# A change to a kernel

A Trainium2 kernel in Tile. Each change is traced through the code before it is run; then its result is given, and at the end why.

## The inputs

The reference program's inputs, by name, type and shape:

~~~text
x: float32 [32, 64, 256]
ctx_2048: float32 [32, 64, 256]
mask_BxS2_bk0: bool [32, 64]
L0_attn_Wq: float32 [256, 256]
L0_attn_bq: float32 [256]
L0_attn_Wk: float32 [256, 64]
L0_attn_bk: float32 [64]
L0_attn_Wv: float32 [256, 64]
L0_attn_bv: float32 [64]
L0_attn_Wo: float32 [256, 256]
L0_attn_bo: float32 [256]
L0_attn_alpha: float32 [16]
L0_xattn_gamma: float32 []
L0_ffn_Wr: float32 [8, 256]
L0_ffn_Wg: float32 [8, 176, 256]
L0_ffn_Wu: float32 [8, 176, 256]
L0_ffn_Wd: float32 [8, 256, 176]
L0_ffn_Wsg: float32 [352, 256]
L0_ffn_Wsu: float32 [352, 256]
L0_ffn_Wsd: float32 [256, 352]
L1_attn_W_in: float32 [1288, 256]
L1_attn_conv_w: float32 [768, 4]
L1_attn_conv_b: float32 [768]
L1_attn_dt_bias: float32 [8]
L1_attn_A_log: float32 [8]
L1_attn_D: float32 [8]
L1_attn_norm_weight: float32 [512]
L1_attn_W_out: float32 [256, 512]
L1_xattn_norm_w: float32 [256]
L1_xattn_wq: float32 [256, 256]
L1_xattn_wk: float32 [256, 256]
L1_xattn_wv: float32 [256, 256]
L1_xattn_wo: float32 [256, 256]
L1_xattn_wg: float32 [256, 256]
L1_ffn_gate_w: float32 [8, 256]
L1_ffn_w1: float32 [704, 256]
L1_ffn_w3: float32 [704, 256]
L1_ffn_w2: float32 [256, 704]
L1_ffn_a1: float32 [8, 16, 256]
L1_ffn_b1: float32 [8, 704, 16]
L1_ffn_a3: float32 [8, 16, 256]
L1_ffn_b3: float32 [8, 704, 16]
L1_ffn_a2: float32 [8, 16, 704]
L1_ffn_b2: float32 [8, 256, 16]
~~~

## The kernel

This version passes the check below. Parts that the changes do not touch are left out, as marked.

~~~python
import math
from contextlib import ExitStack
import numpy as np
import concourse.bass as bass
import concourse.tile as tile
from concourse import mybir
from concourse._compat import with_exitstack
F32 = mybir.dt.float32
F32R = mybir.dt.float32r
U8 = mybir.dt.uint8
I32 = mybir.dt.int32
AF = mybir.ActivationFunctionType
ALU = mybir.AluOpType
AX = mybir.AxisListType
PSUM = bass.MemoryType.PSUM
DRAM = bass.MemoryType.DRAM
MUL, ADD, SUB, MAX, MIN = ALU.mult, ALU.add, ALU.subtract, ALU.max, ALU.min
P = 128
B, S, D = 32, 64, 256
NT = B * S // P
NB = 4
TPB = NT // NB
BT = TPB * P
NEG = -1.0e30
LN_EPS = 1e-5
E0, F0, FS0 = 8, 176, 352
EF = E0 * F0
FT = EF + FS0
NFC = (FT + P - 1) // P
F1 = 704
NF1 = (F1 + P - 1) // P
_OFF, C_W = {}, 0
for _n, _w in (
    ("cos", 16), ("sin", 8), ("nsin", 8), ("caus", 64), ("hm", 8), ("gm", 4), ("ones2", 32),
    ("tri", 64), ("after", P), ("id", P), ("lt", 64), ("selA", P), ("selB", P),
    ("mA", 1), ("mB", 1), ("jm", 4), ("two", P), ("ahead", 64), ("selb", P),
):
    _OFF[_n] = (C_W, C_W + _w)
    C_W += _w
def _bc(ap, axis, n):
    ap = ap.unsqueeze(axis)
    shape = list(ap.shape)
    shape[axis] = n
    return ap.to_broadcast(shape)
def _interleave(programs, width, lag=1):
    waiting, running, since = list(programs), [], lag
    while waiting or running:
        if waiting and len(running) < width and (since >= lag or not running):
            ready, g = waiting[0] if isinstance(waiting[0], tuple) else (None, waiting[0])
            if ready is None or ready():
                waiting.pop(0)
                running.append(g)
                since = 0
            else:
                assert running
        for g in list(running):
            if next(g, "end") == "end":
                running.remove(g)
        since += 1
def _after(ready, program):
    while not ready():
        yield
    yield from program
UPTO = 6
B1, W1, L1 = 2, 10, 3
L4, L5, W5 = 2, 2, 11
I5 = 9
A3, R3 = 4, 3
W2, L2, G2 = 4, 8, (4, 4)
@with_exitstack
def decoder_kernel(ctx: ExitStack, tc: tile.TileContext, a, out):
    nc = tc.nc
    mm = nc.tensor.matmul
    tt = nc.vector.tensor_tensor
    gtt = nc.gpsimd.tensor_tensor
    const = ctx.enter_context(tc.tile_pool(name="const", bufs=1))
    res = ctx.enter_context(tc.tile_pool(name="res", bufs=1))
    sm = ctx.enter_context(tc.tile_pool(name="sm", bufs=3))
    dram = ctx.enter_context(tc.tile_pool(name="dram", bufs=1, space=DRAM))
    banks = {}
    def use_psum(phase, name, **bufs):
        banks.clear()
        for tag, n in bufs.items():
            banks[tag] = phase.enter_context(
                tc.tile_pool(name=f"{name}{tag}", bufs=n, space=PSUM)
            )
    def ps1(name, tag="s"):
        return banks[tag].tile([P, 512], F32, tag=tag, name=name)
    def ps2(name, tag="d"):
        return banks[tag].tile([P, 2, 512], F32, tag=tag, name=name)
    def split(hi, lo, src, hi_engine=nc.gpsimd, lo_engine=nc.gpsimd):
        if hi_engine is nc.scalar:
            nc.scalar.copy(hi, src)
        else:
            hi_engine.tensor_copy(hi, src)
        lo_engine.tensor_tensor(lo, src, hi, SUB)
    def fetch(parts, src, stage, lo_engine=nc.gpsimd, scale=None):
        shape = list(src.shape)
        s = stage[0:shape[0], 0:int(np.prod(shape[1:]))]
        if len(shape) == 3:
            s = s.rearrange("p (k n) -> p k n", k=shape[1])
        nc.sync.dma_start(out=s, in_=src)
        if scale is not None:
            scale(s)
        split(*parts, s, nc.scalar, lo_engine)
    def mm3(o, terms, start=True, stop=True, again=False):
        n = len(terms)
        for k, ((lh, ll), (rh, rl)) in enumerate(terms):
            for f, (x, y) in enumerate(((ll, rh), (lh, rl), (lh, rh))):
                mm(
                    o, lhsT=x, rhs=y, start=start and k == 0 and f == 0,
                    stop=stop and k == n - 1 and f == 2, skip_group_check=again,
                )
    def use_table(name):
        tc.keep_in_program_order(nc.scalar.preload_act_table_set(name))
    def use_exp():
        use_table("natural_log_exp_and_others")
    def use_silu():
        use_table("silu_and_others")
    def rsqrt_of(dst, src, eps, scale=1.0):
        nc.scalar.activation(dst, src, AF.Ln, bias=eps, scale=scale)
        nc.scalar.activation(dst, dst, AF.Exp, scale=-0.5)
    use_exp()
    cst = const.tile([P, C_W], F32, name="cst")
    nc.sync.dma_start(out=cst, in_=a["consts"])
    K = {n: cst[:, lo:hi] for n, (lo, hi) in _OFF.items()}
    ident, hmask, tri = K["id"], K["hm"], K["tri"]
    def exact(pool, n):
        t = pool.tile([P, P], F32R, name=n + "r")
        nc.scalar.copy(t, K[n])
        return t
    def spread(name, w, pool):
        n = a[w].shape[0]
        t = pool.tile([P, n], F32, name=name)
        nc.sync.dma_start(out=t, in_=a[w].partition_broadcast(P))
        return t
    eps_ln = const.tile([P, 1], F32, name="eps_ln")
    nc.vector.memset(eps_ln, LN_EPS)
    eps_rms = const.tile([P, 1], F32, name="eps_rms")
    nc.vector.memset(eps_rms, 1e-6)
    ngamma = spread("gamma", "L0_gamma", const)
    nc.vector.tensor_scalar(ngamma, ngamma, -1.0, None, MUL)
    xt = [res.tile([P, D], F32, name=f"x{i}") for i in range(NT)]
    xTh = [res.tile([P, 2, BT], F32R, name=f"xTh{i}") for i in range(NB)]
    xTl = [res.tile([P, 2, BT], F32R, name=f"xTl{i}") for i in range(NB)]
    def xT_of(blk, k, s=slice(None)):
        return xTh[blk][:, k, s], xTl[blk][:, k, s]
    def halves(w, *idx):
        return w[0][idx], w[1][idx]
    def ln_stats(t, mv):
        st = sm.tile([P, 6], F32, name="ln_st")
        nc.vector.bn_stats(st, t)
        nc.vector.bn_aggr(mv, st)
    def ln_apply(i, t, mean, rstd):
        nc.vector.tensor_scalar(xt[i], t, mean, rstd, SUB, MUL)
    def transpose_x(i):
        blk, j = divmod(i, TPB)
        pt = ps1("pt_x")
        for k in range(2):
            nc.tensor.transpose(pt[:, k * P:(k + 1) * P], xt[i][:, k * P:(k + 1) * P], ident)
        yield
        v = pt[:, 0:2 * P].rearrange("p (k t) -> p k t", k=2)
        h = xTh[blk][:, :, j * P:(j + 1) * P]
        nc.scalar.copy(h, v)
        yield
        tt(xTl[blk][:, :, j * P:(j + 1) * P], v, h, SUB)
    def layernorm(i, t, transposed=True):
        mv = sm.tile([P, 2], F32, name="ln_mv")
        ln_stats(t, mv)
        yield
        rs = sm.tile([P, 1], F32, name="ln_rs")
        rsqrt_of(rs, mv[:, 1:2], eps_ln)
        yield
        ln_apply(i, t, mv[:, 0:1], rs)
        if transposed:
            yield
            yield from transpose_x(i)
    def rsqrt_newton(dst, v, n):
        half = sm.tile([P, n], I32, name="rq_half")
        nc.vector.tensor_scalar(half, v.bitcast(I32), 1, None, ALU.arith_shift_right)
        nc.vector.tensor_scalar(dst.bitcast(I32), half, -1.0, float(0x5F3759DF), MUL, ADD)
        u = sm.tile([P, n], F32, name="rq_u")
        for _ in range(3):
            nc.vector.scalar_tensor_tensor(u, dst, -0.5, dst, MUL, MUL)
            tt(u, u, v, MUL)
            nc.vector.scalar_tensor_tensor(dst, u, 1.5, dst, ADD, MUL)
    def layernorm_block(blk, ts, transposed=True):
        mv = sm.tile([P, TPB, 2], F32, name="ln_mv4")
# ... lines 189 to 191 left out
        rs = sm.tile([P, TPB], F32, name="ln_rs4")
        v = sm.tile([P, TPB], F32, name="ln_v4")
        nc.vector.tensor_scalar(v, mv[:, :, 1], LN_EPS, None, ADD)
        rsqrt_newton(rs, v, TPB)
        for j in range(TPB):
            ln_apply(blk * TPB + j, ts[j], mv[:, j, 0:1], rs[:, j:j + 1])
            yield
            if transposed:
                yield from transpose_x(blk * TPB + j)
    def ranks(pool, scratch, sc, n):
        gt, eq = scratch.rearrange("p (a n e j) -> a p n e j", a=2, e=8, j=8)
        of_j = _bc(sc, 2, 8)
        of_e = _bc(sc, 3, 8)
        tt(gt, of_j, of_e, ALU.is_gt)
        tt(eq, of_j, of_e, ALU.is_equal)
        tt(eq, eq, _bc(K["lt"].rearrange("p (e j) -> p e j", e=8), 1, n), MUL)
        tt(gt, gt, eq, ADD)
        rk = pool.tile([P, n, 8], F32, name="rk")
        nc.vector.tensor_reduce(rk, gt, AX.X, ADD)
        return rk
    def router_logits(pool, stage, blk, wr):
# ... lines 213 to 220 left out
        lg = pool.tile([P, TPB, 8], F32, name="lg")
# ... lines 222 to 224 left out
    def dump():
        for i in range(NT):
            nc.sync.dma_start(out=out[i * P:(i + 1) * P, :], in_=xt[i])
    NR = 3
    layer0 = ctx.enter_context(ExitStack())
    w2p = layer0.enter_context(tc.tile_pool(name="w2p", bufs=1))
    cps, cms, xss = [], [], []
    def init2():
        for n in range(NR):
            cps.append(w2p.tile([P, 4, 4, D], F32R, name=f"cp{n}"))
            cms.append(w2p.tile([P, 2, 4, 4, 32], F32, name=f"cm{n}"))
            xss.append(w2p.tile([P, 4, D], F32R, name=f"xs{n}"))
# ... lines 237 to 256 left out
    dcs = [dram.tile([P, 8, 3, D], F32, name=f"dc{n}") for n in range(2)]
    def stack_context(pool, n, dq):
        parts = [pool.tile([P, D], F32R, name=f"c{k}", bufs=1) for k in "hl"]
        fetch(
            parts,
            a["ctx"][n * 1024:(n + 1) * 1024, :]
            .rearrange("(p d) q -> p d q", d=8)[:, dq, :],
            pool.tile([P, D], F32, name="cn", bufs=1),
        )
        for c, v in enumerate((parts[0], parts[0], parts[1])):
            nc.sync.dma_start(out=dcs[n][:, dq, c, :], in_=v.bitcast(F32))
    def ctx2(i):
# ... lines 269 to 276 left out
        cT = w2p.tile([P, 2, P], F32, name="cT")
# ... lines 278 to 286 left out
    with ExitStack() as phase:
        w0p = phase.enter_context(tc.tile_pool(name="w0p", bufs=1))
        use_psum(phase, "p1", s=8)
        wk = phase.enter_context(tc.tile_pool(name="p1", bufs=B1))
        st = phase.enter_context(tc.tile_pool(name="st1", bufs=2))
        def stage():
            return st.tile([P, 512], F32, name="stg")
        def load_split(name, src, n, lo_engine):
            h = w0p.tile([P, 2, n], F32R, name=name + "h")
            lo = w0p.tile([P, 2, n], F32R, name=name + "l")
            for k in range(2):
                fetch((h[:, k], lo[:, k]), src[:, k, :], stage(), lo_engine)
            return h, lo
        def load_xT(blk, at, n, lo_engine):
            f = slice(at, at + n)
            parts = xTh[blk][:, :, f], xTl[blk][:, :, f]
            fetch(
                parts,
                a["xT"].rearrange("(k p) t -> p k t", p=P)[:, :, blk * BT + at:blk * BT + at + n],
                stage(), lo_engine,
            )
        def load_x(i):
            nc.sync.dma_start(out=xt[i], in_=a["x"][i * P:(i + 1) * P, :])
        wqkv = load_split("wqkv", a["L0_qkv"].rearrange("(k p) n -> p k n", p=P), 384, nc.vector)
        load_xT(0, 0, P, nc.vector)
        bias = w0p.tile([P, 640], F32R, name="bias")
# ... lines 313 to 321 left out
        caus = w0p.tile([P, 8, S], F32R, name="caus")
# ... lines 323 to 326 left out
        NV = 2 * (17 // L1 + 2)
        vbd = []
        for n in range(NV):
            t = w0p.tile([P, 2, 32], F32, name=f"vbd{n}")
            nc.gpsimd.memset(t, 0.0)
            vbd.append(t)
        def prepare():
            for i in range(2, TPB):
                load_x(i)
            yield
            for blk in range(1, NB):
                for at in range(0, BT, 2 * P):
                    load_xT(blk, at, 2 * P, nc.vector)
                for i in range(blk * TPB, (blk + 1) * TPB):
                    load_x(i)
# ... lines 342 to 353 left out
        def tile1(i):
# ... lines 355 to 371 left out
            sq = wk.tile([P, 20, 16], F32, name="sq", tag="scr")
            nc.scalar.activation(sq.rearrange("p h d -> p (h d)"), pq[:, 0:320], AF.Square)
            yield
            rn = sm.tile([P, 20], F32, name="rn")
# ... lines 376 to 384 left out
            qk = wk.tile([P, 20, 16], F32, name="qk")
            tt(qk, pq[:, 0:320].rearrange("p (h d) -> p h d", d=16), _bc(rn, 2, 16), MUL)
            yield
            ro = wk.tile([P, 20, 16], F32, name="ro")
            tt(ro, qk, _bc(K["cos"], 1, 20), MUL)
            cr = wk.tile([P, 20, 8, 2], F32, name="cr", tag="scr")
# ... lines 391 to 396 left out
            qx = wk.tile([P, 4, 2, 4, 16], F32R, name="qx")
            kx = wk.tile([P, 2, 2, 64], F32R, name="kx")
# ... lines 399 to 418 left out
            kT = wk.tile([P, 2 * P], F32, name="kT")
            nc.scalar.copy(kT, ptk[:, 0:2 * P])
            qT = wk.tile([P, 2, 4, S], F32R, name="qT")
# ... lines 422 to 426 left out
            kbd = wk.tile([P, 2, 2, 4, S], F32R, name="kbd")
# ... lines 428 to 434 left out
            for b in range(2):
                psc = ps1("psc")
                mm(psc, lhsT=idr, rhs=caus.rearrange("p h s -> p (h s)"), start=True, stop=False)
                for p in range(2):
                    for v in range(2):
                        mm(
                            psc[:, p * 256:(p + 1) * 256],
                            lhsT=qT[:, b, 2 * p:2 * p + 2, :].rearrange("p i q -> p (i q)"),
                            rhs=kbd[:, v, b].rearrange("p g s -> p (g s)"),
                            start=False, stop=v == 1 and p == 1,
                        )
                sc.append(psc.rearrange("p (h s) -> p h s", s=S))
            yield
            pr = wk.tile([P, 2, 8, S], F32, name="pr")
            mx = sm.tile([P, 2, 8], F32, name="mx")
# ... lines 450 to 456 left out
            for b in range(2):
                ppt.append(ps1("ppt"))
                for c in range(4):
                    nc.tensor.transpose(
# ... lines 461 to 465 left out
            prT = wk.tile([P, 2, 4, P], F32, name="prT")
# ... lines 467 to 482 left out
            R = wk.tile([P, 256], F32, name="R")
# ... lines 484 to 486 left out
            yf = wk.tile([P, 2, 2, S], F32, name="yf")
# ... lines 488 to 494 left out
            yh = wk.tile([P, 2, P], F32R, name="yh")
            yl = wk.tile([P, 2, P], F32R, name="yl")
# ... lines 497 to 506 left out
            t = wk.tile([P, D], F32, name="t")
            tt(t, po[:, 0:D], xt[i], ADD)
            yield from layernorm(i, t, transposed=False)
        _interleave([tile1(0), prepare()] + [tile1(i) for i in range(1, NT)], W1 + 1, L1)
    if UPTO == 1:
        return dump()
# ... lines 513 to 515 left out
    def size3(c):
        return min(P, FT - c * P)
    def both(pool, name, *shape):
        return [pool.tile([P, *shape], F32R, name=name + n) for n in "hl"]
    def load3(c, pool, stage):
        m = size3(c)
        f = slice(c * P, c * P + m)
        gu, wd = both(pool, f"gu{c}", 2, 2, m), both(pool, f"wd{c}", D)
        w3[c] = gu, wd
        for n, w in enumerate(("L0_g", "L0_u")):
            src = a[w].rearrange("(k p) n -> p k n", p=P)[:, :, f]
            fetch(halves(gu, slice(None), n), src, stage(), nc.vector)
            yield
        fetch(halves(wd, slice(0, m)), a["L0_d"][f, :], stage())
        yield
    def start3():
        w3e = layer3.enter_context(tc.tile_pool(name="w3e", bufs=1, side="right"))
        def stage():
            return w3e.tile([P, D], F32, name="stg3e", bufs=2)
        wr = both(w3e, "wr3", 2, 8)
        oh = w3e.tile([P, EF], F32R, name="oh")
        wT = [w3e.tile([P, BT], F32R, name=f"wT{blk}") for blk in range(NB)]
        wx = [w3e.tile([P, TPB, 64], F32R, name=f"wx{n}") for n in range(2)]
        e3.update(wr=wr, oh=oh, wT=wT, wx=wx, pool=w3e)
        for t in [oh] + wT + wx:
            nc.gpsimd.memset(t.bitcast(F32), 0.0)
            yield
        fetch(wr, a["L0_r"].rearrange("(k p) n -> p k n", p=P), stage())
        yield
        for n in range(0, EF, D):
            f = slice(n, min(n + D, EF))
            s = stage()[0:8, 0:f.stop - n]
            nc.sync.dma_start(out=s, in_=a["onehot"][:, f])
            for r in (0, 32):
                nc.scalar.copy(oh[r:r + 8, f], s)
            yield
        for c in range(EARLY3):
            yield from load3(c, w3e, stage)
    def scratch3():
        return e3["pool"].tile([P, BT], F32, name="scr3")
    def router3(wk, scratch, blk):
        lg = yield from router_logits(wk, scratch, blk, e3["wr"])
        mx = wk.tile([P, TPB], F32, name="rt_mx")
        nc.vector.tensor_reduce(mx, lg, AX.X, MAX)
        ex = wk.tile([P, TPB, 8], F32, name="rt_ex")
        tt(ex, lg, _bc(mx, 2, 8), SUB)
        yield
        nc.scalar.activation(ex, ex, AF.Exp)
        yield
        den = wk.tile([P, TPB], F32, name="rt_den")
        nc.vector.tensor_reduce(den, ex, AX.X, ADD)
        nc.vector.reciprocal(den, den)
        tt(ex, ex, _bc(den, 2, 8), MUL)
        rk = ranks(wk, scratch(), ex, TPB)
        sel = wk.tile([P, TPB, 8], F32, name="rt_sel")
        nc.vector.tensor_scalar(sel, rk, 1.5, None, ALU.is_lt)
        tt(ex, ex, sel, MUL)
        w = e3["wx"][blk % 2]
        split(w[:, :, 0:8], w[:, :, 32:40], ex)
        yield
        pw = ps1("pwT")
        for j in range(TPB):
            nc.tensor.transpose(pw[0:64, j * P:(j + 1) * P], w[:, j].bitcast(F32), ident)
        nc.scalar.copy(e3["wT"][blk][0:64], pw[0:64])
        yield
    with ExitStack() as phase:
        use_psum(phase, "p2", d=2, sS=2, sW=1, s=1)
        wk2 = phase.enter_context(tc.tile_pool(name="p2", bufs=2))
        isq = 1.0 / math.sqrt(8.0)
        done2, ln2 = set(), set()
        def tile2(i):
            assert i < NR or i - NR in done2
            cp, cm, xs = cps[i % NR], cms[i % NR], xss[i % NR]
            xhl = wk2.tile([P, 2, D], F32R, name="xhl")
            split(xhl[:, 0], xhl[:, 1], xt[i], nc.scalar)
            dx = dram.tile([P, 3, D], F32, name=f"dx{i}")
# ... lines 592 to 601 left out
            nm = wk2.tile([P, 2, 4, 4], F32, name="nm")
# ... lines 603 to 613 left out
                            AX.X, MAX, negate=True,
                        )
                    yield
            nmx = wk2.tile([P, 2, 4, 4, 2], F32R, name="nmx")
            split(nmx[:, :, :, :, 0], nmx[:, :, :, :, 1], nm)
            pm = ps1("pm")
            for c in range(2):
                nc.tensor.transpose(
                    pm[0:32, c * P:(c + 1) * P],
                    nmx[:, c].bitcast(F32).rearrange("p a j v -> p (a j v)"), ident,
                )
            ms = wk2.tile([32, D], F32, name="ms")
            nc.scalar.copy(ms, pm[0:32, 0:D])
            for g in range(4):
                nc.sync.dma_start(
                    out=xs[96:104, g, :].bitcast(F32), in_=ms[8 * g:8 * g + 8, :]
                )
            for _ in range(G2[1]):
                yield
            pw = ps1("pw", "sW")
            def weigh(es, j):
                for k in range(2):
                    for g in range(4):
                        mm(
                            pw[32 * g:32 * g + 32, j // 3 * D:(j // 3 + 1) * D],
                            lhsT=cm[:, k, g, j, :], rhs=es[g // 2][:, g % 2, k, :],
                            start=j % 3 == 0 and k == 0, stop=j >= 2 and k == 1,
                        )
            before = None
            for j in range(4):
                es = []
                for gg in range(2):
                    pT = ps2("pT")
                    for q in range(2):
                        g = 2 * gg + q
                        for k in range(2):
                            mm(
                                pT[:, q, k * D:(k + 1) * D],
                                lhsT=cp[:, g, j, k * P:(k + 1) * P], rhs=xs[:, g, :],
                                start=True, stop=True,
                            )
                    e = wk2.tile([P, 2, 2, D], F32, name="e", bufs=5)
                    nc.scalar.activation(
                        e.rearrange("p q k f -> p q (k f)"), pT, AF.Exp, scale=isq
                    )
                    es.append(e)
                    yield
                if before is not None:
                    weigh(*before)
                before = (es, j)
            weigh(*before)
            done2.add(i)
            if i + NR < NT:
                ctx2(i + NR)
            ab = wk2.tile([P, 2, D], F32, name="ab")
            nc.scalar.copy(ab.rearrange("p n q -> p (n q)"), pw)
            yield
            pD = ps1("pD")
            for n in range(2):
                mm(pD[:, 0:D], lhsT=K[("selA", "selB")[n]], rhs=ab[:, n], start=n == 0, stop=n == 1)
            rd = wk2.tile([P, D], F32, name="rd")
            nc.scalar.activation(rd, pD[:, 0:D], AF.Ln)
            nc.scalar.activation(rd, rd, AF.Exp, scale=-1.0)
            u = wk2.tile([P, D], F32, name="u2")
            tt(u, pD[:, 0:D], rd, MUL)
            nc.vector.scalar_tensor_tensor(rd, u, 2.0, rd, SUB, MUL)
            o = wk2.tile([P, D], F32, name="o2")
            gtt(o, ab[:, 1], K["mB"].to_broadcast([P, D]), MUL)
            nc.vector.scalar_tensor_tensor(o, ab[:, 0], K["mA"], o, MUL, ADD)
            yield
            gtt(o, o, rd, MUL)
            yield
            nc.vector.scalar_tensor_tensor(xt[i], o, ngamma, xt[i], MUL, ADD)
            yield from layernorm(i, xt[i])
            ln2.add(i)
        programs = [tile2(i) for i in range(NT)]
        programs.insert(A3, start3())
        for n, blk in enumerate(range(NB - 1)):
            at = min((blk + 1) * TPB + R3, NT + 1 + n)
            programs.insert(at, _after(
                lambda n=(blk + 1) * TPB: ln2 >= set(range(n)),
                router3(wk2, scratch3, blk),
            ))
        _interleave(programs, W2, L2)
    if UPTO <= 2:
        return dump()
    layer0.close()
    with ExitStack() as phase:
        w3p = phase.enter_context(tc.tile_pool(name="w3p", bufs=1))
        wk = phase.enter_context(tc.tile_pool(name="p3", bufs=2))
        use_psum(phase, "p3", d=2, sA=2, s=2)
        oh, wT = e3["oh"], e3["wT"]
        def stage():
            return wk.tile([P, D], F32, name="stg3", bufs=6)
        def rest3():
            for c in range(EARLY3, NFC):
                for _ in load3(c, w3p, stage):
                    pass
                yield
        def block3(blk):
            acc = [ps1("acc3", "sA") for _ in range(2)]
            late = []
            def down(c, m, h):
                for n in range(2):
                    f = slice(n * P, (n + 1) * P)
                    mm3(
                        acc[n], [(halves(w3[c][1], slice(0, m), f), h)],
                        start=c == 0, stop=c == NFC - 1,
                    )
            for c in range(NFC):
                m = min(P, FT - c * P)
                f = slice(c * P, c * P + m)
                pg = ps2("pg")
                for w in range(2):
                    mm3(pg[0:m, w, :], [
                        (halves(w3[c][0], slice(None), w, k), xT_of(blk, k)) for k in range(2)
                    ])
                routed = c * P < EF
                if routed:
                    pw = ps1("pwb")
                    mm(pw, lhsT=oh[:, f], rhs=wT[blk], start=True, stop=True)
                sg = wk.tile([P, BT], F32, name="sg")
                nc.scalar.activation(sg[0:m], pg[0:m, 0, :], AF.Silu)
                h = wk.tile([P, BT], F32, name="h", bufs=3)
                tt(h[0:m], pg[0:m, 1, :], sg[0:m], MUL)
                if routed:
                    tt(h[0:m], pw[0:m], h[0:m], MUL)
                hx = [wk.tile([P, BT], F32R, name=f"h{n}", bufs=3) for n in "hl"]
                split(hx[0][0:m], hx[1][0:m], h[0:m], nc.scalar)
                late.append((c, m, (hx[0][0:m], hx[1][0:m])))
                if len(late) > 2:
                    down(*late.pop(0))
                yield
            for u in late:
                down(*u)
            dT = wk.tile([P, 2, BT], F32, name="dT")
            for n in range(2):
                nc.scalar.copy(dT[:, n], acc[n])
            yield
            ts = []
            for j in range(TPB):
                pt = ps1("pt3")
                for n in range(2):
                    nc.tensor.transpose(
                        pt[:, n * P:(n + 1) * P], dT[:, n, j * P:(j + 1) * P], ident
                    )
                t = xt[blk * TPB + j]
                tt(t, pt[:, 0:D], t, ADD)
                ts.append(t)
                yield
            yield from layernorm_block(blk, ts)
        last = router3(wk, scratch3, NB - 1)
        for _ in range(3):
            next(last)
        use_silu()
        loads = rest3()
        next(loads)
        blocks = [block3(blk) for blk in range(NB)]
        def first_block():
            for _ in blocks[0]:
                next(loads, None)
                yield
        _interleave([first_block(), last] + blocks[1:], 3, NFC)
    layer3.close()
    if UPTO <= 3:
# ... lines 779 to 782 left out
    def size6(c):
        return min(P, F1 - c * P)
    def load6(c, pool, stage):
        m = size6(c)
# ... lines 787 to 801 left out
        yield
    e6, blocks4 = {}, []
    layer6 = ctx.enter_context(ExitStack())
    def start6():
        blocks4[-1].close()
        w6e = layer6.enter_context(tc.tile_pool(name="w6e", bufs=1, side="right"))
        def stage():
            return w6e.tile([P, D], F32, name="stg6e")
        wr6, a13 = both(w6e, "wr6", 2, 8), both(w6e, "a13", 2, 2, P)
        sel = w6e.tile([P, 5, P], F32R, name="sel6")
        rT = w6e.tile([P, BT], F32R, name="rT")
        rts = [w6e.tile([P, TPB, 32], F32R, name=f"rt6{n}") for n in range(2)]
        e6.update(wr=wr6, a13=a13, sel=sel, rT=rT, rts=rts)
        for t in rts:
            nc.gpsimd.memset(t.bitcast(F32), 0.0)
        fetch(wr6, a["L1_r"].rearrange("(k p) n -> p k n", p=P), stage())
        yield
        for n in range(2):
            src = a["L1_a13"][n].rearrange("(k p) n -> p k n", p=P)
            fetch(halves(a13, slice(None), n), src, stage())
            yield
        for n in range(5):
            s = stage()[:, 0:P]
            nc.sync.dma_start(out=s, in_=a["choices"][:, n * P:(n + 1) * P])
            nc.scalar.copy(sel[:, n], s)
            yield
        for c in range(EARLY6):
            yield from load6(c, w6e, stage)
    def router6(wk, stage, blk):
        lg = yield from router_logits(wk, stage, blk, e6["wr"])
        rt = e6["rts"][blk % 2]
        mx = sm.tile([P, TPB], F32, name="rt_mx")
        nc.vector.tensor_reduce(mx, lg, AX.X, MAX)
        ex = wk.tile([P, TPB, 8], F32, name="rt_ex")
        tt(ex, lg, _bc(mx, 2, 8), SUB)
        yield
        nc.scalar.activation(ex, ex, AF.Exp)
        rk = ranks(wk, stage(), lg, TPB)
        yield
        w = wk.tile([P, 2, TPB], F32, name="rt_w")
        for n in range(2):
            oh = rt[:, :, 8 * n:8 * n + 8]
            nc.vector.tensor_scalar(oh, rk, float(n), None, ALU.is_equal)
            g = wk.tile([P, TPB, 8], F32, name="rt_g")
            tt(g, ex, oh, MUL)
            nc.vector.tensor_reduce(w[:, n], g, AX.X, ADD)
        den = wk.tile([P, TPB], F32, name="rt_den")
        tt(den, w[:, 0], w[:, 1], ADD)
        nc.vector.reciprocal(den, den)
        tt(w, w, _bc(den, 1, 2), MUL)
        for n in range(2):
            split(rt[:, :, 16 + 2 * n], rt[:, :, 17 + 2 * n], w[:, n])
        for _ in range(4):
            yield
        pw = ps1("pwT6")
        for j in range(TPB):
            nc.tensor.transpose(pw[0:32, j * P:(j + 1) * P], rt[:, j].bitcast(F32), ident)
        nc.scalar.copy(e6["rT"][32 * blk:32 * blk + 32], pw[0:32])
        yield
    with ExitStack() as phase:
        w4p = phase.enter_context(tc.tile_pool(name="w4p", bufs=1))
        wk = phase.enter_context(tc.tile_pool(name="p4", bufs=2))
        blocks4 += [ExitStack() for _ in range(NB)]
        xbcs, szs = [None] * NB, [None] * NB
        for n in reversed(range(NB)):
            pool = blocks4[n].enter_context(tc.tile_pool(name=f"b4{n}", bufs=1, side="right"))
            xbcs[n] = pool.tile([P, 6, BT], F32, name=f"xbc{n}")
            szs[n] = pool.tile([P, TPB, 512], F32, name=f"sz{n}")
        use_psum(phase, "p4", s=8)
        def load_split4(pool, name, src, k, n, scale=None):
            h = pool.tile([P, k, n], F32R, name=name + "h")
            lo = pool.tile([P, k, n], F32R, name=name + "l")
            for kk in range(k):
                for at in range(0, n, 512):
                    f = slice(at, min(at + 512, n))
                    by = scale and (lambda s, kk=kk: scale(s, kk))
                    fetch(
                        (h[:, kk, f], lo[:, kk, f]), src[kk * P:(kk + 1) * P, f],
                        wk.tile([P, 512], F32, name="stg4", tag="cv", bufs=4), scale=by,
                    )
            return h, lo
        win = load_split4(w4p, "win", a["L1_in"], 2, 1288)
        convw = w4p.tile([P, 6, 5], F32, name="convw")
# ... lines 885 to 888 left out
        nw = w4p.tile([P, 4], F32, name="nw")
        nc.sync.dma_start(out=nw, in_=a["L1_nw"].rearrange("(k p) -> p k", p=P))
        def by_nw(s, k):
            nc.vector.tensor_scalar(s, s, nw[:, k:k + 1], None, MUL)
        wout = load_split4(w4p, "wout", a["L1_out"], 4, D, by_nw)
        after, idr = exact(w4p, "after"), exact(w4p, "id")
        ahead = w4p.tile([P, 8, S], F32R, name="ahead")
        nc.gpsimd.tensor_copy(ahead, _bc(K["ahead"], 1, 8))
        vs = w4p.tile([P, NT, 8], F32, name="dtv")
        dts = vs
        dax = [w4p.tile([P, NT, 8], F32R, name=f"da{n}") for n in "hl"]
        stage_of, used4, done4 = [0] * NB, set(), set()
        def stage():
            return wk.tile([P, BT], F32, name="scr", bufs=1)
        def in_project(blk):
            for c in range(6):
# ... lines 905 to 909 left out
                cv = wk.tile([P, 8, S], F32, name="cv", bufs=4)
# ... lines 911 to 958 left out
        def tile4(i):
# ... lines 960 to 962 left out
            ra = [wk.tile([P, 8, S], F32R, name=f"ra{n}", tag="cv", bufs=4) for n in "hl"]
# ... lines 964 to 976 left out
            xs = wk.tile([P, P], F32, name="xs4")
# ... lines 978 to 987 left out
            xdt = wk.tile([P, 4, 2, 64], F32, name="xdt")
# ... lines 989 to 993 left out
            seg = wk.tile([P, 8, S], F32, name="seg")
            nc.scalar.activation(seg, pc.rearrange("p (h l) -> p h l", h=8), AF.Exp)
            xsk = wk.tile([P, 4, 2, 64], F32, name="xsk")
# ... lines 997 to 1013 left out
            y = wk.tile([P, 512], F32, name="y4")
# ... lines 1015 to 1019 left out
            ms = sm.tile([P, 4], F32, name="ms4")
# ... lines 1021 to 1034 left out
            yT = [wk.tile([P, 4, P], F32R, name=f"yT{n}") for n in "hl"]
# ... lines 1036 to 1045 left out
            t = wk.tile([P, D], F32, name="t4")
            tt(t, po[:, 0:D], xt[i], ADD)
            yield from layernorm(i, t)
            done4.add(i)
        w5, blocks, done5 = {}, {}, set()
        def weights5():
            nx = w4p.tile([P, 2], F32, name="nx")
            nc.sync.dma_start(out=nx, in_=a["L1_nx"].rearrange("(k p) -> p k", p=P))
            flat = [w.rearrange("p k n -> p (k n)") for w in win]
            def by_nx(s):
                for k in range(2):
                    nc.vector.tensor_scalar(s[:, k], s[:, k], nx[:, k:k + 1], None, MUL)
            for n, name in enumerate("kqvog"):
                w5[name] = [
                    w[:, n * 512:(n + 1) * 512].rearrange("p (k n) -> p k n", k=2) for w in flat
                ]
                fetch(
                    w5[name], a[f"L1_{name}"].rearrange("(k p) n -> p k n", p=P),
                    xbcs[0][:, n], nc.vector, by_nx if name in "gq" else None,
                )
                yield
        def start5():
            for n in range(NB - 1):
                blocks4[n].close()
            pool = phase.enter_context(tc.tile_pool(name="p5", bufs=2))
            w5["pool"] = pool
            mk = stage()[:, 0:NT * S // 4].bitcast(I32).rearrange("p (i s) -> p i s", i=NT)
            by_b = a["mask"].rearrange("(i b) s -> b i s", b=2)
            for b in range(2):
                nc.sync.dma_start(out=mk[64 * b:64 * b + 64], in_=by_b[b].partition_broadcast(64))
            mf = pool.tile([P, NT, S], F32, name="mf", tag="kT5")
            nc.vector.tensor_copy(mf, mk.bitcast(U8))
            anyk = pool.tile([P, NT], F32, name="anyk", bufs=1)
            nc.vector.tensor_reduce(anyk, mf, AX.X, MAX)
            mrow = pool.tile([P, NT, S], F32R, name="mrow", bufs=1)
# ... lines 1081 to 1088 left out
            for n in range(9):
                t = pool.tile([P, 8, 32], F32, name=f"vbd5{n}", bufs=1)
                nc.gpsimd.memset(t, 0.0)
                vbd.append(t)
        def project5(blk):
            cT = [w5["pool"].tile([P, 2, BT], F32R, name=f"cT{n}") for n in "hl"]
            qT = w5["pool"].tile([P, 2, BT], F32, name="qT5")
            kT = w5["pool"].tile([P, 2, BT], F32, name="kT5")
# ... lines 1097 to 1101 left out
            yield
            assert done4 >= set(range((blk + 1) * TPB))
            for dst, w, src in ((kT, w5["k"], cT), (qT, w5["q"], (xTh[blk], xTl[blk]))):
                for c in range(2):
# ... lines 1106 to 1115 left out
        def tile5(i):
# ... lines 1117 to 1124 left out
            rx = sm.tile([P, 4], F32, name="rx", bufs=10)
            nc.scalar.activation(stage()[:, 0:D], xt[i], AF.Square, accum_out=rx[:, 0:1])
            kbd = w5["pool"].tile([P, 2, 2, 8, S], F32, name="kbd5")
# ... lines 1128 to 1134 left out
            yield
            vb = [vbd[(2 * i + b) % len(vbd)] for b in range(2)]
            for b in range(2):
                for h in range(2):
# ... lines 1139 to 1150 left out
            for c in range(2):
                psc.append(ps1("psc5"))
                mm(psc[c], lhsT=w5["selb"], rhs=_bc(w5["mrow"][:, i, :], 1, 8), start=True, stop=False)
                for b in range(2):
# ... lines 1155 to 1161 left out
            pr = [wk.tile([P, 8, S], F32, name="pr5", tag=t) for t in ("seg", "xdt")]
            mx = sm.tile([P, 2, 8], F32, name="mx")
# ... lines 1164 to 1172 left out
            for c in range(2):
                ppt.append(ps1("ppt5"))
                for n in range(4):
                    nc.tensor.transpose(
# ... lines 1177 to 1180 left out
            prT = [wk.tile([P, 4, P], F32, name="prT5", tag=t) for t in ("xsk", "y4")]
# ... lines 1182 to 1185 left out
            for c in range(2):
                for b in range(2):
                    for n in range(4):
                        o = c * P + 64 * b
                        mm(
                            pav[32 * n:32 * n + 32, o:o + 64],
                            lhsT=vb[b][:, 4 * c + n, :], rhs=prT[c][:, n, 64 * b:64 * b + 64],
                            start=True, stop=True,
                        )
                for n in range(4):
                    mm(
                        pav[32 * n:32 * n + 32, (2 + c) * P:(3 + c) * P],
                        lhsT=K["ones2"], rhs=prT[c][:, n, :], start=True, stop=True,
                    )
            yield
            R = wk.tile([P, 512], F32, name="R5", tag="cv", bufs=4)[:, 0:2 * P]
            nc.scalar.activation(R, pav[:, 2 * P:4 * P], AF.Ln)
            nc.scalar.activation(R, R, AF.Exp, scale=-1.0)
            yield
            yf = wk.tile([P, 4, P], F32, name="yf5", tag="cv", bufs=4)[:, 0:2]
            flat = "p c t -> p (c t)"
            tt(yf.rearrange(flat), pav[:, 0:2 * P], R, MUL)
            yield
            yx = [wk.tile([P, 4, P], F32R, name=f"y5{n}", tag=f"yT{n}")[:, 0:2] for n in "hl"]
            nc.scalar.copy(yx[0], yf)
            yield
            gtt(yx[1], yf, yx[0], SUB)
            yield
            s = slice(j * P, (j + 1) * P)
            pg = ps1("pg5")
            mm3(pg[:, 0:D], [
                (xT_of(blk, k, s), halves(w5["g"], slice(None), k)) for k in range(2)
            ])
            yield
            gate = wk.tile([P, 512], F32, name="gate", tag="cv", bufs=4)[:, 0:D]
            nc.vector.tensor_scalar(gate, pg[:, 0:D], rx[:, 3:4], 87.0, MUL, MIN)
            yield
            nc.scalar.activation(gate, gate, AF.Exp)
            nc.scalar.activation(gate, gate, AF.Ln, bias=1.0)
            nc.scalar.activation(gate, gate, AF.Exp, scale=-1.0)
            po = ps1("po5")
            mm3(po[:, 0:D], [
                (halves(yx, slice(None), k), halves(w5["o"], slice(None), k)) for k in range(2)
            ])
            yield
            t = wk.tile([P, D], F32, name="t5", tag="t4")
            nc.vector.scalar_tensor_tensor(
                t, po[:, 0:D], w5["anyk"][:, i:i + 1], gate, MUL, MUL
            )
            tt(t, t, xt[i], ADD)
            yield from layernorm(i, t)
            done5.add(i)
        def at_block(blk, c):
            return lambda: stage_of[blk] >= c
        def first(done, n):
            return lambda: done >= set(range(n))
        _interleave([in_project(0)] + [
            (at_block(blk - 1, 4), in_project(blk)) for blk in range(1, NB)
        ], 2)
        use_exp()
        nc.scalar.activation(na, na, AF.Exp)
        nc.vector.tensor_scalar(na, na, -1.0, None, MUL)
        steps(0, 2)
        steps(2, NT)
        programs = [tile4(i) for i in range(NT)]
        programs.insert(I5, (first(used4, TPB), weights5()))
        programs.append((first(used4, 3 * TPB), start5()))
        programs.append(project5(0))
        for blk in range(NB):
            programs.append((lambda blk=blk: blk in blocks, tile5(blk * TPB)))
            if blk + 1 < NB:
                programs.append((first(done4, (blk + 2) * TPB), project5(blk + 1)))
            if blk == 0:
                programs.append((first(used4, NT), start6()))
            programs += [tile5(i) for i in range(blk * TPB + 1, (blk + 1) * TPB)]
            if blk:
                programs.append(_after(first(done5, blk * TPB), router6(wk, stage, blk - 1)))
        _interleave(programs, W5, L5)
    if UPTO <= 5:
        return dump()
    with ExitStack() as phase:
        w6p = phase.enter_context(tc.tile_pool(name="w6p", bufs=1))
        wk = phase.enter_context(tc.tile_pool(name="p6", bufs=2))
        use_psum(phase, "p6", d=2, sA=2, s=2)
        def stage():
            return wk.tile([P, D], F32, name="stg6")
        def chosen(blk, n):
            q = slice(32 * blk, 32 * blk + 32)
            p = ps1("pch")
            mm(p, lhsT=e6["sel"][q, n, :], rhs=e6["rT"][q], start=True, stop=True)
            return p
        def prologue6(blk, got):
            xa = wk.tile([P, 2, BT], F32, name="xa", bufs=1)
            for n in range(2):
                p = ps1("pxa")
                mm3(p, [(halves(e6["a13"], slice(None), n, k), xT_of(blk, k)) for k in range(2)])
                nc.scalar.mul(xa[:, n], p, 2.0)
                yield
            for name, which in (("xm1", OH1), ("xm21", OH21)):
                p = chosen(blk, which)
                got[name] = [wk.tile([P, 2, BT], F32R, name=name + n) for n in "hl"]
                for n in range(2):
                    xm = wk.tile([P, BT], F32, name="xm", bufs=1)
                    tt(xm, p, xa[:, n], MUL)
                    split(got[name][0][:, n], got[name][1][:, n], xm, nc.scalar)
                    yield
            for name, which in (("cw1", CW1), ("cw2", CW2)):
                p = chosen(blk, which)
                got[name] = wk.tile([P, BT], F32, name=name)
                nc.scalar.copy(got[name], p)
                yield
        def block6(blk, got):
            pa2 = [ps1("pa2", "sA") for _ in range(2)]
            acc = wk.tile([P, NF1, BT], F32, name="acc", bufs=1)
            ph, gx = {}, {}
            def A(c, n):
                m, (w13, b13, _, _) = size6(c), w6[c]
                if n == 0:
                    ph[c] = ps2("ph")
                o = ph[c][0:m, n, :]
                mm3(o, [
                    (halves(w13, slice(None), n, k), xT_of(blk, k)) for k in range(2)
                ] + [(halves(b13, slice(None), n), halves(got["xm1"], slice(None), n))])
            def C(c):
                m, (w13, b13, _, _) = size6(c), w6[c]
                for n in range(2):
                    mm3(ph[c][0:m, n, :], [
                        (halves(b13, slice(None), n), halves(got["xm21"], slice(None), n))
                    ], start=False, again=True)
            def act(c, n):
                m = size6(c)
                sg = wk.tile([P, BT], F32, name="sg6")
                nc.scalar.activation(sg[0:m], ph[c][0:m, 0, :], AF.Silu)
                g = acc[0:m, c] if n == 0 else wk.tile([P, BT], F32, name="g6", bufs=1)[0:m]
                tt(sg[0:m], ph[c][0:m, 1, :], sg[0:m], MUL)
                tt(g, sg[0:m], got[("cw1", "cw2")[n]][0:m], MUL)
                x = [wk.tile([P, BT], F32R, name=f"g6{k}{n}") for k in "hl"]
                split(x[0][0:m], x[1][0:m], g, nc.scalar)
                gx[c, n] = x[0][0:m], x[1][0:m]
                if n:
                    tt(acc[0:m, c], acc[0:m, c], g, ADD)
            def E(c):
                m = size6(c)
                for n in range(2):
                    mm3(
                        pa2[n], [(halves(w6[c][2], slice(0, m)), gx.pop((c, n)))],
                        start=c == 0, stop=c == NF1 - 1,
                    )
            for c in range(NF1 + 2):
                if c < NF1:
                    A(c, 0)
                if 0 < c <= NF1:
                    C(c - 1)
# ... lines 1339 to 1348 left out
            for n, which in enumerate((OH1, OH2)):
                p = chosen(blk, which)
                r = wk.tile([P, BT], F32, name="lr", tag="sg6")
                nc.scalar.mul(r, p, 2.0)
                tt(r, pa2[n], r, MUL)
                low.append(r)
            lr = wk.tile([P, BT], F32, name="g6", bufs=1)
            tt(lr, low[0], low[1], ADD)
            lx = [wk.tile([P, BT], F32R, name=f"g6{k}0") for k in "hl"]
            split(*lx, lr, nc.scalar)
            po = [ps1("po6", "sA") for _ in range(2)]
            for c in range(NF1):
                m = size6(c)
                x = [wk.tile([P, BT], F32R, name=f"g6{k}1") for k in "hl"]
# ... lines 1363 to 1373 left out
            dT = wk.tile([P, 2, BT], F32, name="xa", bufs=1)
# ... lines 1375 to 1378 left out
            for j in range(TPB):
# ... lines 1380 to 1385 left out
                tt(t, pt[:, 0:D], t, ADD)
                ts.append(t)
                yield
            yield from layernorm_block(blk, ts, transposed=False)
            for i in range(blk * TPB, (blk + 1) * TPB):
                nc.sync.dma_start(out=out[i * P:(i + 1) * P, :], in_=xt[i])
        got = [{} for _ in range(NB)]
        last = router6(wk, lambda: wk.tile([P, BT], F32, name="sg6"), NB - 1)
        for n, _ in enumerate(prologue6(0, got[0])):
            if n < 4:
                next(last)
        use_silu()
        b2 = both(w6p, "b2", D)
        def rest6():
            for c in range(EARLY6, NF1):
                for _ in load6(c, w6p, stage):
                    pass
                yield
            fetch(b2, a["L1_b2"], stage())
        loads = rest6()
        next(loads)
        before = None
        for blk in range(NB):
            main = block6(blk, got[blk])
            programs = [main]
            if blk == 0:
                programs = [loads, main, last]
            if blk + 1 < NB:
                programs.append(prologue6(blk + 1, got[blk + 1]))
            _interleave(programs, 3)
def _consts():
    c = np.zeros((P, C_W), np.float32)
    def put(name, v):
        lo, hi = _OFF[name]
        c[:, lo:hi] = v
# ... lines 1421 to 1449 left out
def _choices():
    r, m = np.arange(32)[:, None], np.arange(P)[None, :]
    first, second = r == m // 16, r == 8 + m // 16
    own = [first, second, second.astype(np.float32) - first]
    own += [np.broadcast_to(r // 2 == n, (32, P)) for n in (8, 9)]
    return np.tile(np.concatenate(own, axis=1).astype(np.float32), (4, 1))
# ... lines 1456 to 1494 left out
def kernel(**inputs):
    import concourse.bacc as bacc
    from concourse.bass_utils import run_bass_kernel_spmd
    arrays = _arrays({k: np.asarray(v) for k, v in inputs.items()})
    nc = bacc.Bacc("TRN2", target_bir_lowering=False, num_devices=1)
    a = {
        n: nc.dram_tensor(f"in_{n}", v.shape, mybir.dt.from_np(v.dtype), kind="ExternalInput").ap()
        for n, v in arrays.items()
    }
    out = nc.dram_tensor("out_0", (B * S, D), F32, kind="ExternalOutput").ap()
# ... lines 1505 to 1509 left out
~~~

## The check

Each version is built for the chip and then run in the instruction-level simulator with its race detector on. The run must end, and the outputs must be finite and agree with the reference within bounds. A version can fail by a data race, a semaphore race, a deadlock, NaN or inf, wrong values, a read of memory that it has not written, or a refusal by the build. The simulator fills memory that was never written with NaN and refuses most reads of bytes that still belong to an earlier tile. Tile gives a tile its slot at its first write; tiles of one tag take their slots in the order in which the code first writes them, while other ready work may be reordered; a deadlock over slots is found when the kernel is built.

## Change 1, to the kernel above

~~~diff
--- before.py
+++ after.py
@@ -42,25 +42,26 @@
     shape = list(ap.shape)
     shape[axis] = n
     return ap.to_broadcast(shape)
-def _interleave(programs, width, lag=1):
-    waiting, running, since = list(programs), [], lag
-    while waiting or running:
+def _interleave(programs, width, lag=1, aside=()):
+    waiting, running, since, aside = list(programs), [], lag, list(aside)
+    beside = []
+    while waiting or running or aside or beside:
         if waiting and len(running) < width and (since >= lag or not running):
             ready, g = waiting[0] if isinstance(waiting[0], tuple) else (None, waiting[0])
             if ready is None or ready():
                 waiting.pop(0)
                 running.append(g)
                 since = 0
-            else:
-                assert running
-        for g in list(running):
-            if next(g, "end") == "end":
-                running.remove(g)
+        for x in list(aside):
+            if x[0]():
+                aside.remove(x)
+                beside.append(x[1])
+        assert running or beside
+        for some in running, beside:
+            for g in list(some):
+                if next(g, "end") == "end":
+                    some.remove(g)
         since += 1
-def _after(ready, program):
-    while not ready():
-        yield
-    yield from program
 UPTO = 6
 B1, W1, L1 = 2, 10, 3
 L4, L5, W5 = 2, 2, 11
@@ -686,15 +687,14 @@
             nc.vector.scalar_tensor_tensor(xt[i], o, ngamma, xt[i], MUL, ADD)
             yield from layernorm(i, xt[i])
             ln2.add(i)
-        programs = [tile2(i) for i in range(NT)]
-        programs.insert(A3, start3())
-        for n, blk in enumerate(range(NB - 1)):
-            at = min((blk + 1) * TPB + R3, NT + 1 + n)
-            programs.insert(at, _after(
+        _interleave([tile2(i) for i in range(NT)], W2, L2, [
+            (lambda: len(ln2) >= A3, start3())
+        ] + [
+            (
                 lambda n=(blk + 1) * TPB: ln2 >= set(range(n)),
                 router3(wk2, scratch3, blk),
-            ))
-        _interleave(programs, W2, L2)
+            ) for blk in range(NB - 1)
+        ])
     if UPTO <= 2:
         return dump()
     layer0.close()
@@ -1258,9 +1258,12 @@
             if blk == 0:
                 programs.append((first(used4, NT), start6()))
             programs += [tile5(i) for i in range(blk * TPB + 1, (blk + 1) * TPB)]
-            if blk:
-                programs.append(_after(first(done5, blk * TPB), router6(wk, stage, blk - 1)))
-        _interleave(programs, W5, L5)
+        _interleave(programs, W5, L5, [
+            (
+                lambda n=(blk + 1) * TPB: e6 and done5 >= set(range(n)),
+                router6(wk, stage, blk),
+            ) for blk in range(NB - 1)
+        ])
     if UPTO <= 5:
         return dump()
     with ExitStack() as phase:
~~~

### Trace

1. The diff, hunk by hunk.
 - `_interleave` gains `aside`, a list of (condition, generator). A ready entry moves to `beside`, outside `width`. Each round advances `running` first, then `beside`. The assertion becomes `running or beside`, and `_after` is deleted.
 - Phase 2: `start3()` leaves the ordinary list at index A3 = 4 and becomes an aside with condition `len(ln2) >= 4`. `router3` for blocks 0 to 2 becomes asides with `ln2 >= set(range(n))`, n = 4, 8, 12. Buffers concerned: `wr3`, `oh`, `wT*`, `wx*`, `stg3e`, `scr3`, PSUM tag `s`.
 - Phases 4/5: `router6` for blocks 0 to 2 becomes asides with `e6 and done5 >= ...`. Buffers: `wr6`, `rt6*`, `rT`, `scr`, PSUM tag `s`.

2. The new loop. Can it stop early or assert? In the first round `since = lag` and `running` is empty, so the first program enters and `running` is non-empty. At the end of phase 2, all sixteen tiles are in `ln2`, so every remaining aside passes its condition before the assertion is evaluated. The rounds terminate, and `lambda n=...` binds n by default argument, so late binding does no harm. In the printed lines `_after` had only the two users that the diff replaces.

3. When does `start3` begin now? `ln2.add(i)` is the last line of `tile2(i)`. The tiles enter in order with lag 8 and all have the same printed yields, so `ln2` fills as 0, 1, 2, 3. Some lines of tile2 are left out, but even if the fill were out of order, the router's condition needs at least four members, so `start3` starts no later than router3(0). With in-order finishing, tile2(3) ends in round r, and in round r+1 both `len(ln2) >= 4` and `ln2 >= {0,1,2,3}` are true. The loop `for x in list(aside)` appends `start3()` and then `router3(0)` to `beside` in that same round.

4. Does `e3["wr"]` exist at the router's first advance? `start3` is advanced first, and its first step reaches `e3.update(wr=wr, ...)` and one memset before it yields. So the router finds every key and no KeyError arises. The keys name tiles, though, and whether their bytes are written is a separate question.

5. `start3` by hand, one step a round. `for t in [oh] + wT + wx` has 1 + 4 + 2 = 7 trips, each ending in `yield`:
 - step 1: memset `oh`
 - steps 2 to 5: memset wT0, wT1, wT2, wT3
 - step 6: memset wx0
 - step 7: memset wx1
 - step 8: `fetch(wr, a["L0_r"]...)`, the first write of `wr`
 - steps 9 to 14: the one-hot columns, since EF = 1408 and D = 256 give six trips, then the early weights.

6. router3(0) by hand. `router_logits` is partly left out, so its number of yields, y, needs a bound. The printed phase 3 code gives one: `for _ in range(3): next(last)` precedes `use_silu()`, and router3's Exp must be emitted under the exp table set, because the Trainium skill's ScalarE page says that a function missing from the active set gives wrong results, and that loads are placed per set. The Exp sits after y yields plus the yield following `tt(ex, lg, ...)`, so it is emitted in step y + 2. Having it emitted by step 3 requires y <= 1. This is an inference from the intended ordering of the table loads, not from the missing lines. It puts the logits, which need `wr`, in step 1 or 2, since `nc.vector.tensor_reduce(mx, lg, AX.X, MAX)` stands in step y + 1 <= 2.

7. Is `wr` written before that read? With both generators starting in the same round, router step 2 coincides with `start3` step 2, the memset of wT0. The fetch into `wr` is emitted only in step 8. The logit matmuls are therefore emitted about six rounds ahead of the first write of `wr3h` and `wr3l`. Tile's dependencies follow code order, so the later fetch is not a producer for the earlier read; at most it is ordered behind it. The operand has no prior writer at all.

8. Would a larger y close it? It would take y of at least 7 to delay the matmuls to step 8, where `start3` runs first within the round. That contradicts the three advances of `last` in step 6. The suspicion stays open as a fault.

9. A second look at the same pair, not depending on `wr`. The router writes `split(w[:, :, 0:8], w[:, :, 32:40], ex)` in step y + 3, which is 4 with y = 1, and transposes all of `w[:, j]`, 64 columns, in step 5. `for t in [oh] + wT + wx` clears wx0 only in step 6. With y = 1, columns 8:32 and 40:64 then have no writer before `nc.tensor.transpose(pw[0:64, ...], w[:, j]...)`. The later memset also lands after the split, but with y = 1 its zeros do not reach this transpose. The result goes into `wT[0][0:64]`, whose memset was in step 2, so that destination is not the issue. With y = 1 this is a further read of unwritten bytes.

10. Did the old order hide this? There `start3` stood at index 4 of the programs, ahead of tile2(4), and router3(0) at min(4 + 3, 17) = 7. The router then entered after two further ordinary programs behind `start3`, with at least L2 = 8 rounds between entries: 24 rounds or more after `start3`. Its step 8 was long past. The gap came from list position, and neither new condition tests that `start3` has reached its fetch.

11. Blocks 1 and 2: router3(1) waits for eight tiles. Another four tile2 entries at lag 8 put that far beyond step 14, so `wr` and wx1 are filled by then. Only block 0 is exposed.

12. PSUM tag `s` in phase 2 has one buffer, and the routers no longer count toward width 4. Each user writes its bank and reads it from ACT or DVE. An extra interleaved user makes a later first write on TensorE wait for the earlier reads. Printed router3 code emits the `pwT` transposes and their copy in one step, so no cycle shows. The logits' lines are left out.

13. Phase 5. Does router6 repeat the fault? `start6` emits `for t in rts: memset` and `fetch(wr6, ...)` before its first yield, and `e6` becomes non-empty within that same step. A router6 admitted through `e6 and ...` is advanced only after that, so `wr6` and both `rt6` tiles have writers. `rT` is written by slices of 32 partitions, one slice a block, and read in phase 6. This place closes.

14. Weighing. The first fault met is block 0's router in phase 2: it consumes `wr3` before any write, and with y = 1 then also wx0 columns before their memset. Both follow from emission order rather than timing, so any schedule meets them. NaN would be the consequence, but the access itself is refused or flagged first as unwritten memory. The remaining doubt is whether the builder itself stops on a tile read before it has a slot. The forecast is a read of memory never written.

Verdict before the run: it reads memory that it has not written, or goes out of bounds (chance of passing: 4 in 100).

### Result

The version read memory that it had not written, or went out of bounds.

~~~text
RuntimeError: Attempt to read data for sbuf tensor wr3l_3487 (id: 571) accessed memory that's potentially conflicting with
  - pr_2108 (line 449, id: 401)
~~~

## Trying a fix

Step 7 found it: `wr3l_3487` (id 571) is `wr`'s low half, read by router3(0) before its fetch; its bytes still belong to phase 1's `pr_2108` (line 449, id 401). Admission must follow `start3`'s fetch, hence also step 9's `wx` memsets; publishing `e3` there supplies both.

~~~diff
--- before.py
+++ after.py
@@ -538,9 +538,9 @@
         wT = [w3e.tile([P, BT], F32R, name=f"wT{blk}") for blk in range(NB)]
         wx = [w3e.tile([P, TPB, 64], F32R, name=f"wx{n}") for n in range(2)]
-        e3.update(wr=wr, oh=oh, wT=wT, wx=wx, pool=w3e)
         for t in [oh] + wT + wx:
             nc.gpsimd.memset(t.bitcast(F32), 0.0)
             yield
         fetch(wr, a["L0_r"].rearrange("(k p) n -> p k n", p=P), stage())
+        e3.update(wr=wr, oh=oh, wT=wT, wx=wx, pool=w3e)
         yield
         for n in range(0, EF, D):
@@ -692,5 +692,5 @@
         ] + [
             (
-                lambda n=(blk + 1) * TPB: ln2 >= set(range(n)),
+                lambda n=(blk + 1) * TPB: "wr" in e3 and ln2 >= set(range(n)),
                 router3(wk2, scratch3, blk),
             ) for blk in range(NB - 1)
~~~

Key `wr` now appears in `start3`'s eighth step, after all seven memsets and the fetch, so router3(0) enters a round later with its inputs written. `start3` stays in `beside` until then, so the assertion holds. No tile is added. The remaining risk is the freer interleaving over the single PSUM buffer of tag `s`, and the still unrun router6 asides; both look sound in the printed lines. Chance of passing: 84 in 100.

The patched version passed the check.

The pass confirms that publishing `e3` after the fetch, with the test `"wr" in e3`, cures the fault; a chip did not run it. It orders the `wx0` memset ahead of the router too, though no run tested that read alone. Given up is block 0's router starting in the same round as `start3`; the asides outside `width` stay. The `router6` asides pass as part of the whole and need no mending by the printed lines.

## Why change 1 failed

The rule that decides is in the check above: the simulator refuses most reads of bytes that still belong to an earlier tile. Tile takes dependencies from code order, so a write emitted after the read cannot be its producer. Before the change list position and the entry lag `L2` kept the two apart.

A chip would meet the fault too, though this was not run there. By the code, the matmuls would take stale phase 1 bytes as router weights, and the later fetch could not repair the logits.

The trace in hindsight. The forecast was right. Steps 3 and 5 decided it, and they hold: block 0's router is admitted in the same round as `start3`, whose fetch of `wr` comes only in its eighth step.

Step 6 rested on an inference about `router_logits`, which is left out; the result agrees that the logits came too early. It does not confirm the bound y <= 1, or the distance of about six rounds in step 7. The "must" of step 6 is too strong: the Trainium skill's page "ScalarE: Activation LUTs" also says that a compiler pass puts a table load before every activation that needs one, so an Exp emitted after `use_silu()` need not be wrong. Step 8 leans on the same bound. Step 12 also rested on those lines, and the pass met no deadlock over tag `s`. The result settles step 14's doubt: the build did not stop it, and the simulator refused the read. Step 14 was wrong to expect NaN from memory never written: the message names bytes that still belong to the earlier tile `pr_2108`. Step 9's second fault was not reached, and its step numbers take y = 1 from step 6. Step 13's closure of `router6` agrees with the pass.

To carry over. When list position is replaced by readiness conditions on interleaved generators, check that the producer emits the writes of the bytes that the consumer reads before the consumer emits those reads, by the consumer's condition or by counting the yields of both; the existence of the tile or dictionary key does not show this unless the key is set after those writes, or in the same step as they are, with no yield between.
